# A change to a kernel

A Trainium2 kernel in raw Bass. Each change is traced through the code before it is run; then its result is given, and at the end why.

## The inputs

From the reference program:

~~~python
kernel_name = 'mk_seq_postln_d2_jaxref_r8_1ad02a'
~~~

The reference program's inputs, by name, type and shape:

~~~text
L0_attn_x: float32 [4, 512, 256]
L0_attn_Wq: float32 [256, 256]
L0_attn_Wk: float32 [256, 256]
L0_attn_Wv: float32 [256, 256]
L0_attn_Wo: float32 [256, 256]
L0_attn_Wb: float32 [256, 16]
L0_ffn_amp_w: float32 [256, 256]
L0_ffn_amp_b: float32 [256]
L0_ffn_ph_w: float32 [256, 256]
L0_ffn_ph_b: float32 [256]
L0_ffn_ent_w: float32 [2, 256, 1024]
L0_ffn_ent_b: float32 [2, 1024]
L0_ffn_ent_pw: float32 [2, 1024, 256]
L0_ffn_ent_pb: float32 [2, 256]
L0_ffn_path_w: float32 [2, 2, 256, 256]
L0_ffn_path_b: float32 [2, 2, 256]
L0_ffn_phase: float32 [2, 2, 256]
L0_ffn_ln3_g: float32 [2, 256]
L0_ffn_ln3_b: float32 [2, 256]
L0_ffn_ln4_g: float32 [2, 256]
L0_ffn_ln4_b: float32 [2, 256]
L1_attn_c_attn_w: float32 [288, 256]
L1_attn_c_attn_b: float32 [288]
L1_attn_c_proj_w: float32 [256, 256]
L1_attn_c_proj_b: float32 [256]
L1_ffn_Wg: float32 [256, 8]
L1_ffn_W: float32 [8, 256, 256]
L1_ffn_b: float32 [8, 256]
~~~

## The kernel

This version passes the check below. Parts that the changes do not touch are left out, as marked.

~~~python
# ... lines 1 to 3 stand in the diff
from concourse import mybir
ALU = mybir.AluOpType
ACT = mybir.ActivationFunctionType
# ... lines 7 to 12 stand in the diff
KD = D // P
R = 32
NT = N // R
G4 = 4
NG = NT // G4
# ... lines 18 to 21 left out
SLOT = 32
NGRP = B * HG
E = 8
PI = float(np.pi)
# ... lines 26 to 30 left out
    def sem(name):
        held.append(nc.alloc_semaphore(prefix + name))
        return held[-1]
    return sem
def bcast(ap, dims):
    return bass.AP(tensor=ap.tensor, offset=ap.offset, ap=[list(ap.ap[0])] + [list(d) for d in dims])
def rows_bcast(dram, offset, n):
    return bass.AP(tensor=dram.tensor, offset=dram.offset + offset, ap=[[0, P], [1, n]])
def heads_stored(eng, g, i):
    eng.wait_ge(g.q_st[i], 16 * NG // 2)
    eng.wait_ge(g.k_st[i], 16 * 4 * NG // 2)
def phase_qkv(nc, g):
    with ExitStack() as ctx:
        sb = lambda n, s, d=F32: ctx.enter_context(nc.sbuf_tensor(n, s, d))
        sem = semaphores(nc, ctx, "")
        WC = 3 * D + H
        w = sb("l0_wqkvb", [P, KD, WC])
        xT = sb("l0_xT", [P, G4, KD, P])
# ... lines 49 to 55 left out
        ld_x, ld_w, ld_i, ld_c = [sem(f"x_loaded{q}") for q in range(NG)], sem("w_loaded"), sem("identity_loaded"), sem("rope_loaded")
# ... lines 57 to 62 left out
        ps = g.ps
# ... lines 64 to 70 left out
        def _(sp):
            def load_x(q):
                for b in range(B):
                    sp.dma_start(g.X[R * b:R * b + R, G4 * q:G4 * q + G4, :], x_d[b, P * q:P * q + P].rearrange("(c i) d -> i c d", i=R)).then_inc(ld_x[q], 16)
            sp.dma_start(g.idf[:, :], g.ident_d).then_inc(ld_i, 16)
            load_x(0)
            load_x(1)
            sp.dma_start(cosT[:, :, :], g.cos_d).then_inc(ld_c, 16)
            sp.dma_start(sinT[:, :, :], g.sin_d).then_inc(ld_c, 16)
            load_x(2)
            load_x(3)
            for q in range(NG):
                if q == LAST:
                    sp.wait_ge(beta_ok, 2 * NG)
# ... lines 85 to 91 left out
        def _(act):
# ... lines 93 to 95 left out
            def transposed(c):
# ... lines 97 to 99 left out
                nc.scalar.copy(xT[:, c % G4, :, :], ps[:, c % 2, 0:KD * P].rearrange("p (k m) -> p k m", k=KD)).then_inc(xT_sb, 1)
            def rows(c):
# ... lines 102 to 104 left out
                nc.scalar.copy(qk[:, c % 8, :], ps[:, 2 + c % 2, :]).then_inc(qk_sb, 1)
            def k_operands(c):
                q, o = c // G4, c % G4 * R
                act.wait_ge(kT_ps, c + 1)
                nc.scalar.copy(g.KT[:, :, c, :], ps[:, 6, :].rearrange("p (g m) -> p g m", g=HG)).then_inc(kk_sb, 1)
                if q >= 2 and c % G4 == 0:
                    act.wait_ge(g.k_st[q % 2], 16 * 4 * (q // 2))
                nc.scalar.copy(QKT[q % 2][:, 4:8, :, o:o + R], ps[:, 6, :].rearrange("p (x b i) -> p x b i", x=4, b=B)).then_inc(kk_sb, 1)
            def exp(q):
                be = g.beta[:, q * G4:(q + 1) * G4, :]
                act.wait_ge(v_sb, (q + 1) * G4)
                nc.scalar.activation(be, be, ACT.Exp, scale=-1.0).then_inc(bexp, 1)
# ... lines 117 to 120 left out
            def k_rows(q):
                act.wait_ge(kn_ok, q + 1)
                nc.scalar.copy(g.VK[:, q * G4:(q + 1) * G4, :, HD:2 * HD], g.KBP[:, q * G4:(q + 1) * G4, :, 0:HD]).then_inc(kr_ok, 1)
# ... lines 124 to 159 left out
        def _(dve):
# ... lines 161 to 188 left out
            def beta_steps(q):
                be = g.beta[:, q * G4:(q + 1) * G4, :]
# ... lines 191 to 287 left out
def phase_delta(nc, g):
    ps = g.ps
    UW = g.KT
    NV, NB2 = 4, 2 * NT
    with ExitStack() as both:
        sb = lambda n, s, d=F32: both.enter_context(nc.sbuf_tensor(n, s, d))
        VA = g.VK[:, :, :, :].rearrange("p c h e -> p (c h e)")[:, 0:NV * 2 * N].rearrange("p (v f j q b e) -> p v f j q b e", v=NV, f=2, j=4, q=2, b=B)
        VC = sb("v_new_and_ones", [P, 2, H, 2 * HD])
        IS = sb("eye_and_state", [P, 2, 2, B, HD])
# ... lines 297 to 299 left out
def delta_blocks(nc, g, ps, UW, VC, IS, eye, own):
    with ExitStack() as ctx:
        sb = lambda n, s, d=F32: ctx.enter_context(nc.sbuf_tensor(n, s, d))
        sem = semaphores(nc, ctx, "")
# ... lines 304 to 478 left out
def delta_scan(nc, g, ps, UW, VA, VC, IS, eye, own, NV, NB2):
    with ExitStack() as ctx:
        sem = semaphores(nc, ctx, "")
        mask_ld, ones_ok = sem("mask_loaded"), sem("ones_rows")
        g.maskq = g.forever.enter_context(nc.sbuf_tensor("mask_q_rows", [P, N], F32, side="right"))
        g.QS, g.KS = (g.ring.enter_context(nc.sbuf_tensor(n, [P, g.NS, HG, N], F32, side="right")) for n in ("q_heads", "kb_heads"))
# ... lines 485 to 509 left out
        def _(dve):
            def state(s, f):
# ... lines 512 to 514 left out
                st = IS[:, f, :, :, :].rearrange("p q b e -> p (q b e)")
# ... lines 516 to 591 left out
def phase_attention(nc, g, name, OT, QT, KT, streamed, max_row, va):
    with ExitStack() as ctx:
        sb = lambda n, s, d=F32: ctx.enter_context(nc.sbuf_tensor(f"{name}_{n}", s, d))
        sem = semaphores(nc, ctx, f"{name}_")
        ps = g.ps
# ... lines 597 to 600 left out
        zero_ok, row_ps, row_ok = sem("max_rows_zeroed"), sem("score_rows_psum"), sem("row_unit_done")
# ... lines 602 to 617 left out
        def _(pe):
# ... lines 619 to 662 left out
            pe.wait_ge(zero_ok, 1)
# ... lines 664 to 680 left out
        def _(dve):
            nc.vector.memset(mx[:, :, :, :], 0.0).then_inc(zero_ok, 1)
            dve.wait_ge(zero_ok, 1)
            for n, (G, u) in enumerate(ROW_ORDER):
                b, gq = G // HG, G % HG
                dve.wait_ge(row_ps, n + 1)
                if u < UNITS:
# ... lines 688 to 694 left out
                    last.then_inc(row_ok, 1)
                else:
                    if G >= 2:
                        dve.wait_ge(e_ps, 2 * UNITS * (G - 1))
                    nc.vector.tensor_tensor(QM[:, G % 2, :], QT(b, gq), ps[:, row_bank(G, UNITS, 0), :], ALU.add).then_inc(row_ok, 1)
        @block.scalar
        def _(act):
            def out_group(G):
                b, gq = G // HG, G % HG
                act.wait_ge(pv_ok, G + 1)
                nc.scalar.copy(OT[:, gq, :, R * b:R * b + R], ps[:, PV_BANK, :].rearrange("p (c i) -> p c i", c=NT)).then_inc(ot_sb, 1)
# ... lines 706 to 726 left out
class LayerNorm:
    def __init__(self, nc, ctx, name, eps):
        self.nc = nc
        sb = lambda n, s: ctx.enter_context(nc.sbuf_tensor(f"{name}_{n}", s, F32))
        sem = semaphores(nc, ctx, f"{name}_")
        self.eps = eps
        self.st, self.mv, self.sd, self.rs = sb("stats", [P, 4, 6]), sb("mean_var", [P, 4, 2]), sb("std", [P, 4, 1]), sb("rstd", [P, 4, 1])
        self.nm, self.nm_ok = sb("neg_mean_rstd", [P, 4, 1]), sem("neg_mean_rstd_ok")
        self.st_ok, self.mv_ok, self.sd_ok, self.rs_ok, self.y_ok = sem("stats_ok"), sem("mean_var_ok"), sem("std_ok"), sem("rstd_ok"), sem("normalized")
    def stats(self, dve, n, x):
        nc, s = self.nc, n % 4
        if n >= 4:
            dve.wait_ge(self.y_ok, n - 3)
        nc.vector.bn_stats(self.st[:, s, :], x).then_inc(self.st_ok, 1)
    def mean_var(self, dve, n):
        dve.wait_ge(self.st_ok, n + 1)
        self.nc.vector.bn_aggr(self.mv[:, n % 4, :], self.st[:, n % 4, :]).then_inc(self.mv_ok, 1)
    def std(self, act, n):
        act.wait_ge(self.mv_ok, n + 1)
        if n >= 4:
            act.wait_ge(self.rs_ok, n - 3)
        self.nc.scalar.activation(self.sd[:, n % 4, :], self.mv[:, n % 4, 1:2], ACT.Sqrt, bias=self.eps).then_inc(self.sd_ok, 1)
    def rstd(self, dve, n):
        dve.wait_ge(self.sd_ok, n + 1)
        self.nc.vector.reciprocal(self.rs[:, n % 4, :], self.sd[:, n % 4, :]).then_inc(self.rs_ok, 1)
    def shift(self, dve, n):
        s = n % 4
        dve.wait_ge(self.rs_ok, n + 1)
        self.nc.vector.scalar_tensor_tensor(out=self.nm[:, s, :], in0=self.mv[:, s, 0:1], scalar=-1.0, in1=self.rs[:, s, :],
                                            op0=ALU.mult, op1=ALU.mult).then_inc(self.nm_ok, 1)
    def apply_act(self, act, n, out, x):
        s = n % 4
        act.wait_ge(self.nm_ok, n + 1)
        self.nc.scalar.activation(out, x, ACT.Identity, scale=self.rs[:, s, :], bias=self.nm[:, s, :]).then_inc(self.y_ok, 1)
    def apply(self, dve, n, out, x):
        s = n % 4
        dve.wait_ge(self.rs_ok, n + 1)
        self.nc.vector.tensor_scalar(out, x, self.mv[:, s, 0:1], self.rs[:, s, :], ALU.subtract, ALU.mult).then_inc(self.y_ok, 1)
def phase_out_proj(nc, g, OT):
    with ExitStack() as ctx:
        sb = lambda n, s, d=F32: ctx.enter_context(nc.sbuf_tensor(f"l1p_{n}", s, d))
        sem = semaphores(nc, ctx, "l1p_")
        ps = g.ps
        W, bias = g.cpT, g.cpb
# ... lines 771 to 776 stand in the diff
        LAG = 7
# ... lines 778 to 787 stand in the diff
                if c >= 2:
                    pe.wait_ge(on_ok, c - 1)
                for q in range(HG):
                    last = nc.tensor.transpose(ps[:, c % 2, q * P:(q + 1) * P], OT[:, q, c, :], g.idf[:, :])
                last.then_inc(o_ps, 1)
            def headsT(c):
                pe.wait_ge(on_ok, c + 1)
                if c >= 2:
                    pe.wait_ge(t_sb, c - 1)
                for k in range(KD):
                    last = nc.tensor.transpose(ps[:, 2 + c % 2, k * P:(k + 1) * P], on[:, c % 2, k * P:(k + 1) * P], g.idf[:, :])
                last.then_inc(t_ps, 1)
            def project(c):
                pe.wait_ge(t_sb, c + 1)
                if c >= 2:
                    pe.wait_ge(u_ok, c - 1)
                for k in range(KD):
                    last = nc.tensor.matmul(ps[:, 4 + c % 2, 0:D], onT[:, c % 2, k, :], W[:, k, :], start=(k == 0), stop=(k == KD - 1))
                last.then_inc(y_ps, 1)
            def xpose(c):
                pe.wait_ge(ln.y_ok, c + 1)
# ... lines 809 to 815 stand in the diff
                    pe.wait_ge(gate_ld, 16)
                pe.wait_ge(x_sb, c + 1)
                for k in range(KD):
                    last = nc.tensor.matmul(ps[:, 7, c * E:(c + 1) * E], g.xTm[:, c, k, :], g.Wg[:, k, :], start=(k == 0), stop=(k == KD - 1))
# ... lines 820 to 822 left out
            for c in range(NT + LAG):
# ... lines 824 to 831 left out
                if c > LAG:
                    logits(c - LAG - 1)
            logits(NT - 1)
        @block.vector
        def _(dve):
            def heads(c):
                dve.wait_ge(o_ps, c + 1)
                if c >= 2:
                    dve.wait_ge(t_ps, c - 1)
                v = ps[:, c % 2, :].rearrange("p (h e) -> p h e", h=H)
                nc.vector.reciprocal(rec[:, c % 2, :], v[:, :, HD]).then_inc(rec_ok, 1)
                dve.wait_ge(rec_ok, c + 1)
                nc.vector.tensor_tensor(on[:, c % 2, :].rearrange("p (h e) -> p h e", h=H), v[:, :, 0:HD],
                                        bcast(rec[:, c % 2, :], [[1, H], [0, HD]]), ALU.mult).then_inc(on_ok, 1)
            def residual(c):
                dve.wait_ge(y_ps, c + 1)
                dve.wait_ge(b_ok, c + 1)
                nc.vector.tensor_tensor(g.X[:, c, :], g.X[:, c, :], ps[:, 4 + c % 2, 0:D], ALU.add).then_inc(u_ok, 1)
            for c in range(NT + 4):
                if c < NT:
                    heads(c)
                if 4 <= c:
                    ln.rstd(dve, c - 4)
                if 2 <= c < NT + 2:
                    residual(c - 2)
                if 4 <= c:
                    ln.shift(dve, c - 4)
                if 2 <= c < NT + 2:
                    dve.wait_ge(u_ok, c - 1)
                    ln.stats(dve, c - 2, g.X[:, c - 2, :])
                    ln.mean_var(dve, c - 2)
        @block.scalar
        def _(act):
            for c in range(NT + LAG):
                if c < NT:
                    act.wait_ge(t_ps, c + 1)
                    if c >= 2:
                        act.wait_ge(y_ps, c - 1)
                    nc.scalar.copy(onT[:, c % 2, :, :], ps[:, 2 + c % 2, 0:KD * P].rearrange("p (k m) -> p k m", k=KD)).then_inc(t_sb, 1)
# ... lines 871 to 877 stand in the diff
        @block.gpsimd
# ... lines 879 to 884 stand in the diff
        for q in range(2):
            sp.dma_start(g.pw[:, l, q, :, :], d["L0_ffn_path_w"][l, q].rearrange("(k p) n -> p k n", p=P)).then_inc(g.path_ld, 16)
    sp.dma_start(g.Wap[:, :, 0:D], d["L0_ffn_amp_w"].rearrange("(k p) n -> p k n", p=P)).then_inc(g.ffn_ld, 16)
    sp.dma_start(g.Wap[:, :, D:], d["L0_ffn_ph_w"].rearrange("(k p) n -> p k n", p=P)).then_inc(g.ffn_ld, 16)
    sp.dma_start(g.bap[:, 0:D], rows_bcast(d["L0_ffn_amp_b"], 0, D)).then_inc(g.ffn_ld, 16)
    sp.dma_start(g.bap[:, D:], rows_bcast(d["L0_ffn_ph_b"], 0, D)).then_inc(g.ffn_ld, 16)
    for x, n in enumerate(("ln4_g", "ln4_b")):
        sp.dma_start(g.gb_last[:, x, :], rows_bcast(d["L0_ffn_" + n], D, D)).then_inc(g.ffn_ld, 16)
VECS = [("phase", 8), ("path_b", 8), ("ent_b", 16), ("ln3_g", 4), ("ln4_g", 4), ("ln3_b", 4), ("ln4_b", 4), ("ent_pb", 4)]
VEC0 = {n: sum(w for _, w in VECS[:i]) for i, (n, _) in enumerate(VECS)}
NVEC = sum(w for _, w in VECS)
def load_early_ffn_weights(sp, g):
    d = g.d
    for n, w in VECS:
        v = d["L0_ffn_" + n]
        sp.dma_start(g.vec_rows[VEC0[n]:VEC0[n] + w, :], bass.AP(tensor=v.tensor, offset=v.offset, ap=[[P, w], [1, P]])).then_inc(g.early_ld, 16)
# ... lines 901 to 908 left out
def phase_proj_weights(nc, g, OT):
    KF = 4 * D // P
    with ExitStack() as ctx:
        sb = lambda n, s, d=F32: ctx.enter_context(nc.sbuf_tensor(f"l0p_{n}", s, d))
        sem = semaphores(nc, ctx, "l0p_")
        ps = g.ps
        W = sb("wo", [P, KD, D])
        rec, on, onT = sb("inv_sum", [P, 2, H]), sb("heads", [P, 2, D]), sb("headsT", [P, 2, KD, P])
# ... lines 917 to 926 left out
        o_ps, rec_ok, on_ok, t_ps, t_sb, y_ps, u_ok = (sem("rows_psum"), sem("inv_sum_ok"), sem("heads_ok"), sem("headsT_psum"), sem("headsT_sbuf"), sem("proj_psum"), sem("residual_added"))
        wo_ld, w_ps, w_free, mod_st, sin_ok, path_st, fold_st = (sem("wo_loaded"), sem("weight_step_psum"), [sem(f"weight_bank_read{i}") for i in range(2)], sem("modulation"),
                                                               sem("sines"), sem("path_weights"), sem("folded"))
        mean_st, slot_ok, quad_st, const_ok = sem("weight_means"), sem("bias_slots"), sem("quadratics"), sem("constants")
        ln = LayerNorm(nc, ctx, "l0p", g.eps[:, 0:1])
# ... lines 932 to 947 left out
        def _(pe):
# ... lines 949 to 954 left out
            def project(c):
                if c == 0:
                    pe.wait_ge(wo_ld, 16)
                pe.wait_ge(t_sb, c + 1)
                if c >= 2:
                    pe.wait_ge(u_ok, c - 1)
                for k in range(KD):
                    last = nc.tensor.matmul(ps[:, 4 + c % 2, 0:D], onT[:, c % 2, k, :], W[:, k, :], start=(k == 0), stop=(k == KD - 1))
                last.then_inc(y_ps, 1)
            def tile(c):
                if c + 1 < NT:
                    rows(c + 1)
                pe.wait_ge(on_ok, c + 1)
                if c >= 2:
                    pe.wait_ge(t_sb, c - 1)
                for k in range(KD):
                    last = nc.tensor.transpose(ps[:, 2 + c % 2, k * P:(k + 1) * P], on[:, c % 2, k * P:(k + 1) * P], g.idf[:, :])
                last.then_inc(t_ps, 1)
                if c:
                    project(c - 1)
# ... lines 975 to 978 left out
            def columns():
                pe.wait_ge(g.early_ld, 16 * EARLY_LOADS)
                nc.tensor.transpose(bank("cols")[:, 0:NVEC], g.vec_rows[0:NVEC, :], g.idf[0:NVEC, 0:NVEC]).then_inc(w_ps, 1)
# ... lines 982 to 993 left out
            def ent_product(l, m):
# ... lines 995 to 999 left out
                nc.tensor.matmul(o[:, m * P:(m + 1) * P], g.idf[:, :], g.idf[:, :], start=False, stop=True).then_inc(w_ps, 1)
# ... lines 1001 to 1127 left out
        def _(dve):
# ... lines 1129 to 1136 left out
            def tile(c):
                if 4 <= c:
                    ln.rstd(dve, c - 4)
                if 2 <= c < NT + 2:
                    dve.wait_ge(y_ps, c - 1)
                    nc.vector.tensor_tensor(g.X[:, c - 2, :], g.X[:, c - 2, :], ps[:, 4 + c % 2, 0:D], ALU.add).then_inc(u_ok, 1)
                if c < NT:
                    heads(c)
                if 4 <= c:
                    ln.shift(dve, c - 4)
                if 2 <= c < NT + 2:
                    dve.wait_ge(u_ok, c - 1)
                    ln.stats(dve, c - 2, g.X[:, c - 2, :])
                    ln.mean_var(dve, c - 2)
# ... lines 1151 to 1157 left out
            def step(ins):
                n[0] += 1
                ins.then_inc(mod_st, 1)
                dve.wait_ge(mod_st, n[0])
# ... lines 1162 to 1227 left out
            def slots():
# ... lines 1229 to 1281 left out
            def tile(c):
                if c < NT:
                    act.wait_ge(t_ps, c + 1)
                    if c >= 2:
                        act.wait_ge(y_ps, c - 1)
                    nc.scalar.copy(onT[:, c % 2, :, :], ps[:, 2 + c % 2, 0:KD * P].rearrange("p (k m) -> p k m", k=KD)).then_inc(t_sb, 1)
                if 3 <= c < NT + 3:
                    ln.std(act, c - 3)
                if 5 <= c:
                    ln.apply_act(act, c - 5, g.X[:, c - 5, :], g.X[:, c - 5, :])
# ... lines 1292 to 1374 left out
def phase_ffn(nc, g):
    with ExitStack() as ctx:
        sb = lambda n, s, d=F32: ctx.enter_context(nc.sbuf_tensor(f"ffn_{n}", s, d))
        sem = semaphores(nc, ctx, f"ffn_")
        ps = g.ps
# ... lines 1380 to 1382 left out
        xT = sb("xT", [P, 4, KD, P])
# ... lines 1384 to 1387 left out
        t_ps, t_sb, z_ps, z_ok, sg_ok, ar_ok, sn_ok, h0_ok, c_ok = (sem("T_psum"), sem("T_sbuf"), sem("z_psum"), sem("z_rows"), sem("sigmoid_tanh"),
                                                                  sem("sine_args"), sem("sines"), sem("h0_rows"), sem("const"))
        m_ps, sq_ok, ie_ok, ch_ok, sr_ok = sem("products_psum"), sem("squares_summed"), sem("inner_products_sbuf"), [sem(f"deviation_sums{q}") for q in range(NG)], sem("deviation_roots")
        y_ps, y_sq, s4_ok, r4_ok, hz_ok, xb_ok, fx_ok = (sem("y_psum"), sem("y_squares"), sem("std4_ok"), sem("rstd4_ok"), sem("h_rows"), sem("x_plus_beta"), sem("x_plus_h"))
        ln = LayerNorm(nc, ctx, "ffnln", g.eps[:, 0:1])
# ... lines 1393 to 1598 left out
        def _(dve):
# ... lines 1600 to 1625 left out
                def step(ins):
                    n[0] += 1
                    ins.then_inc(ch_ok[q], 1)
                    if n[0] not in (1, 5, 13, 14):
                        dve.wait_ge(ch_ok[q], n[0])
# ... lines 1631 to 1653 left out
            def last_rows(c):
                dve.wait_ge(s4_ok, c + 1)
                nc.vector.reciprocal(rs[:, c:c + 1], sd[:, c:c + 1]).then_inc(r4_ok, 1)
# ... lines 1657 to 1660 left out
                nc.vector.tensor_tensor(g.X[:, c, :], g.X[:, c, :], U[:, c, :], ALU.add).then_inc(fx_ok, 1)
# ... lines 1662 to 1664 left out
            def shift(c):
                ln.rstd(dve, c)
                ln.shift(dve, c)
# ... lines 1668 to 1696 left out
        def _(pool):
            for c in range(NT):
                pool.wait_ge(t_ps, T_AT["x", c] + 1)
                nc.gpsimd.tensor_tensor(g.X[:, c, :], g.X[:, c, :], g.gb_last[:, 1, :], ALU.add).then_inc(xb_ok, 1)
            pool.wait_ge(h0_ok, NG)
            nc.gpsimd.memset(g.wq[:, :, :, :, :], 0.0).then_inc(w_pad, 1)
V_ROW = HD + 1
def load_l1_qkv(sp, g):
# ... lines 1705 to 1710 left out
    cb = d["L1_attn_c_attn_b"]
    sp.dma_start(g.qk_bias[:, :], g.slot_one_d).then_inc(g.l1_ld, 16)
    sp.wait_ge(g.l1_ld, 16 * 5)
    for j in range(4):
        for x in range(HG + 1):
            o = HD * (4 * x + j) if x < HG else D
            sp.dma_start(g.qk_bias[SLOT * j:SLOT * j + HD, x:x + 1], bass.AP(tensor=cb.tensor, offset=o, ap=[[1, HD], [1, 1]])).then_inc(g.l1_ld, 16)
    for s in range(2):
        r = SLOT * s + V_ROW
        sp.dma_start(g.qk_bias[r:r + HD // 2, HG:HG + 1], bass.AP(tensor=cb.tensor, offset=D + HD + HD // 2 * s, ap=[[1, HD // 2], [1, 1]])).then_inc(g.l1_ld, 16)
    sp.dma_start(g.cpb[:, :], rows_bcast(d["L1_attn_c_proj_b"], 0, D)).then_inc(g.l1_ld, 16)
L1_LOADS = 5 + 4 * (HG + 1) + 3
def phase_l1_qkv(nc, g):
    with ExitStack() as ctx:
        sem = semaphores(nc, ctx, f"l1q_")
        ps = g.ps
        q_ps, q_sb, v_ps, v_ok, one = sem("qT_psum"), sem("qT_sbuf"), sem("v_psum"), sem("v_ok"), sem("ones")
# ... lines 1728 to 1730 left out
        def _(pe):
# ... lines 1732 to 1738 left out
            for u, (b, x) in enumerate(UNIT):
# ... lines 1740 to 1747 left out
        def _(act):
            for u, (b, x) in enumerate(UNIT):
                act.wait_ge(q_ps, u + 1)
                dst = g.QT1[:, x, b, :] if x < HG else g.KT1[:, b, :]
                nc.scalar.activation(dst, ps[:, 4 + u % 2, :], ACT.Identity, bias=g.qk_bias[:, x:x + 1]).then_inc(q_sb, 1)
        @block.vector
        def _(dve):
            nc.vector.memset(g.VA1[:, :, HD:2 * HD], 1.0).then_inc(one, 1)
            for b in range(B):
# ... lines 1757 to 1889 stand in the diff
        g.eps = sb("epsilons", [P, 2])
        g.NS = 2
        g.q_st, g.k_st = ([ctx.enter_context(nc.semaphore(f"{n}_heads_stored{i}")) for i in range(2)] for n in ("q", "k"))
        g.beta_st = ctx.enter_context(nc.semaphore("beta_stored"))
        g.heads_ld = [ctx.enter_context(nc.semaphore(f"heads_loaded{i}")) for i in range(B)]
# ... lines 1895 to 1898 left out
        with ExitStack() as c2:
            sb2 = lambda n, s, d=F32: c2.enter_context(nc.sbuf_tensor(n, s, d))
# ... lines 1901 to 1919 left out
        g.l1_ld, g.ffn_ld, g.path_ld, g.early_ld = (ctx.enter_context(nc.semaphore(n)) for n in ("l1_params_loaded", "ffn_params_loaded", "path_weights_loaded", "ent_weights_loaded"))
        with ExitStack() as c2:
            sb2 = lambda n, s, d=F32: c2.enter_context(nc.sbuf_tensor(n, s, d))
# ... lines 1923 to 1930 left out
            with ExitStack() as raw:
                g.pw = raw.enter_context(nc.sbuf_tensor("path_w", [P, 2, 2, KD, D], F32))
                phase_proj_weights(nc, g, OT)
            if upto <= 3:
                return
# ... lines 1936 to 1942 stand in the diff
            sb2 = lambda n, s, d=F32: c2.enter_context(nc.sbuf_tensor(n, s, d))
            OT = sb2("l1_heads_out", [P, HG, NT, P])
            with ExitStack() as c3:
                g.QT1 = c3.enter_context(nc.sbuf_tensor("l1_q_heads", [P, HG, B, N], F32, side="right"))
# ... lines 1947 to 1952 stand in the diff
        phase_moe(nc, g)
def consts():
    low = np.float32(-3e38)
    q, k = np.arange(P)[:, None], np.arange(P)[None, :]
    slot = np.arange(P)[:, None] % SLOT
    col, own = np.arange(HD)[None, :], np.arange(2 * B * HD)[None, :]
    inv = (1.0 / (np.float32(10000.0) ** (np.arange(0, HD, 2, dtype=np.float32) / np.float32(HD)))).astype(np.float32)
    th = (np.arange(N, dtype=np.float32)[:, None] * inv).astype(np.float32)
    cos, sin = np.cos(th), np.sin(th)
    lay = lambda a: np.ascontiguousarray(np.tile(a.reshape(NT, R, HD).transpose(1, 0, 2), (B, 1, 1)), dtype=np.float32)
    return {
        "ident": np.eye(P, dtype=np.float32),
# ... lines 1965 to 1970 stand in the diff
    }
_INS = ["L0_attn_x", "L0_attn_Wq", "L0_attn_Wk", "L0_attn_Wv", "L0_attn_Wo", "L0_attn_Wb", "L0_ffn_amp_w", "L0_ffn_amp_b",
        "L0_ffn_ph_w", "L0_ffn_ph_b", "L0_ffn_ent_w", "L0_ffn_ent_b", "L0_ffn_ent_pw", "L0_ffn_ent_pb", "L0_ffn_path_w",
        "L0_ffn_path_b", "L0_ffn_phase", "L0_ffn_ln3_g", "L0_ffn_ln3_b", "L0_ffn_ln4_g", "L0_ffn_ln4_b",
        "L1_attn_c_attn_w", "L1_attn_c_attn_b", "L1_attn_c_proj_w", "L1_attn_c_proj_b", "L1_ffn_Wg", "L1_ffn_W", "L1_ffn_b"]
def build(nc, arrays, upto=99):
    g = Ctx()
# ... lines 1978 to 1989 stand in the diff
    from concourse.bass_utils import run_bass_kernel_spmd as _run
    nc = _bacc.Bacc("TRN2", target_bir_lowering=False, num_devices=1)
    arrays = {n: np.ascontiguousarray(inputs[n]) for n in _INS}
    arrays.update(consts())
# ... lines 1994 to 1996 left out
~~~

## The check

Each version is built for the chip and then run in the instruction-level simulator with its race detector on. The run must end, and the outputs must be finite and agree with the reference within bounds. A version can fail by a data race, a semaphore race, a deadlock, NaN or inf, wrong values, a read of memory that it has not written, or a refusal by the build. The simulator fills memory that was never written with NaN and refuses most reads of bytes that still belong to an earlier tile.

## Change 1, to the kernel above

~~~diff
--- before.py
+++ after.py
@@ -1,3 +1,4 @@
+import itertools
 from contextlib import ExitStack
 import numpy as np
 import concourse.bass as bass
@@ -7,6 +8,7 @@
 AX = mybir.AxisListType
 F32 = mybir.dt.float32
 BF16 = mybir.dt.bfloat16
+I32 = mybir.dt.int32
 P = 128
 B, N, D, H = 4, 512, 256, 16
 HD = D // H
@@ -771,6 +773,7 @@
         rec, on, onT = sb("inv_sum", [P, 2, H]), sb("heads", [P, 2, D]), sb("headsT", [P, 2, KD, P])
         o_ps, rec_ok, on_ok, t_ps, t_sb, y_ps, u_ok, b_ok = (sem("rows_psum"), sem("inv_sum_ok"), sem("heads_ok"), sem("headsT_psum"), sem("headsT_sbuf"),
                                                            sem("proj_psum"), sem("residual_added"), sem("bias_added"))
+        zero, zero_ok = sb("zeros", [P, ZW]), sem("zeros_ok")
         gate_ld, x_ps, x_sb = sem("gate_loaded"), sem("xT_psum"), sem("xT_sbuf")
         ln = LayerNorm(nc, ctx, "l1p", g.eps[:, 0:1])
         block = ctx.enter_context(nc.Block())
@@ -778,10 +781,15 @@
         @block.sync
         def _(sp):
             sp.dma_start(g.Wg[:, :, :], g.d["L1_ffn_Wg"].rearrange("(k p) n -> p k n", p=P)).then_inc(gate_ld, 16)
-            sp.dma_start(g.be[:, :], g.d["L1_ffn_b"]).then_inc(g.we_ld, 16)
+            sp.dma_start(g.route[:, :], g.route_d).then_inc(g.route_ld, 16)
+            sp.dma_start(g.be[:, :, :], bass.AP(tensor=g.d["L1_ffn_b"].tensor, offset=g.d["L1_ffn_b"].offset, ap=[[E * D, 1], [1, E * D]])).then_inc(g.we_ld, 16)
             for e in range(E):
                 sp.dma_start(g.We[:, :, e, :], g.d["L1_ffn_W"][e].rearrange("(k p) n -> p k n", p=P)).then_inc(g.we_ld, 16)
+            sp.wait_ge(zero_ok, 1)
+            for i in range(NZERO):
+                sp.dma_start(bass.AP(tensor=g.sorted_d.tensor, offset=g.sorted_d.offset + i * P * ZW, ap=[[ZW, P], [1, ZW]]), zero[:, :]).then_inc(g.zero_st, 16)
             sp.wait_ge(gate_ld, 16)
+            sp.wait_ge(g.zero_st, 16 * NZERO)
         @block.tensor
         def _(pe):
             def rows(c):
@@ -809,7 +817,7 @@
                 if c:
                     pe.wait_ge(x_sb, c)
                 for k in range(KD):
-                    last = nc.tensor.transpose(ps[:, 6, k * P:(k + 1) * P], g.X[:, c, k * P:(k + 1) * P], g.idf[:, :])
+                    last = nc.tensor.transpose(ps[:, 6, k * P:(k + 1) * P], g.XR[:, c, k * P:(k + 1) * P], g.idf[:, :])
                 last.then_inc(x_ps, 1)
             def logits(c):
                 if c == 0:
@@ -871,7 +879,7 @@
                 if 3 <= c < NT + 3:
                     ln.std(act, c - 3)
                 if 5 <= c < NT + 5:
-                    ln.apply_act(act, c - 5, g.X[:, c - 5, :], g.X[:, c - 5, :])
+                    ln.apply_act(act, c - 5, g.XR[:, c - 5, 0:D], g.X[:, c - 5, :])
                 if c >= LAG:
                     act.wait_ge(x_ps, c - LAG + 1)
                     nc.scalar.copy(g.xTm[:, c - LAG, :, :], ps[:, 6, 0:KD * P].rearrange("p (k m) -> p k m", k=KD)).then_inc(x_sb, 1)
@@ -879,6 +887,8 @@
         def _(pool):
             for c in range(NT):
                 nc.gpsimd.tensor_tensor(g.X[:, c, :], g.X[:, c, :], bias[:, :], ALU.add).then_inc(b_ok, 1)
+                if c == 3:
+                    nc.gpsimd.memset(zero[:, :], 0.0).then_inc(zero_ok, 1)
 def load_ffn_weights(sp, g):
     d = g.d
     for l in range(2):
@@ -1757,133 +1767,174 @@
                 dve.wait_ge(v_ps, b + 1)
                 src = ps[:, 6 + b % 2, :].rearrange("p (t s e) -> p t s e", t=4, s=4)[:, :, 0:2, V_ROW:V_ROW + HD // 2]
                 nc.vector.tensor_copy(g.VA1[:, 4 * b:4 * b + 4, 0:HD].rearrange("p t (s e) -> p t s e", s=2), src).then_inc(v_ok, 1)
+NTS = NT + E - 1
+XW = D + 2
+LOADS = [(t, 1) for t in range(4)] + [(t, 2) for t in range(4, 12, 2)] + [(12, 4), (16, 4), (20, 3)]
+NZERO = 6
+ZW = NTS * XW // NZERO
+ROUTE = list(itertools.accumulate((0, NT, E * E, NTS, NT, P)))
 def phase_moe(nc, g):
     with ExitStack() as ctx:
         sb = lambda n, s, d=F32: ctx.enter_context(nc.sbuf_tensor(f"moe_{n}", s, d))
         sem = semaphores(nc, ctx, f"moe_")
         ps = g.ps
-        We, Wg, be = g.We, g.Wg, g.be
-        xT = g.xTm
-        lg, pr, rk, cb = sb("logits", [P, NT, E]), sb("exps", [P, NT, E]), sb("rank", [P, NT, E]), sb("combine", [P, NT, E])
-        mxl, sm, first = sb("neg_max", [P, NT]), sb("inv_sum", [P, NT]), sb("first_rank", [P, NT])
-        cT = sb("combineT", [E, NT, P])
-        order = sb("order", [P, E])
-        NB = 4
-        acc = sb("acc", [P, NB, D])
-        or_ok, gt, ex_ok, cb_ok, ct_ps, ct_sb, b_ps, y_ps, a_ok = (
-            sem("order_ok"), sem("gate_steps"), sem("exps_ok"), sem("combine_ok"),
-            sem("combineT_psum"), sem("combineT_sbuf"), sem("bias_psum"), sem("expert_psum"), sem("accumulated"))
-        st = g.out_stored
+        We, be, XR, rt = g.We, g.be, g.XR, g.route
+        lim, below, tile_no, row_no, before = (rt[:, ROUTE[i]:ROUTE[i + 1]] for i in range(5))
+        lg, pr, oh = sb("logits", [P, NT, E]), sb("exps", [P, NT, E]), sb("choice", [P, NT, E])
+        mxl, sm, first = sb("max", [P, NT]), sb("sum", [P, NT]), sb("first_rank", [P, NT])
+        cs, cm, tl, tm, st, en = (sb("tile_choices", [P, E]), sb("over_limit", [P, E, NT]), sb("tiles", [P, E]), sb("tiles_below", [P, E, E]), sb("first_tile", [P, E]), sb("end_tile", [P, E]))
+        pf, pos, slot = sb("slots", [P, NT, E]), sb("slot", [P, NT]), sb("slot_int", [P, NT], I32)
+        te, expert = sb("tiles_past", [P, NTS, E]), sb("tile_expert", [P, NTS], I32)
+        ef = sb("tile_expert_f", [P, NTS])
+        order, ones = sb("order", [P, E]), sb("ones", [P, P])
+        xs, row = sb("sorted_rows", [P, NTS, XW]), sb("row_int", [P, NTS], I32)
+        xT, yo = sb("sorted_T", [P, 2, KD, P]), sb("out_rows", [P, 4, D])
+        or_ok, gt, ex_ok, id_ok, pre_ps, cnt_ps, slot_ok, expert_ok = (sem("order_ok"), sem("gate_steps"), sem("exps_ok"), sem("row_numbers"), sem("before_psum"), sem("count_psum"),
+                                                                      sem("slots_ok"), sem("experts_ok"))
+        sorted_st, x_ld = sem("rows_sorted"), [sem(f"sorted_loaded{i}") for i in range(len(LOADS))]
+        t_ps, t_sb, y_ps, u_ok, row_ok = sem("sortedT_psum"), sem("sortedT_sbuf"), sem("expert_psum"), sem("residual_added"), sem("row_int_ok")
+        out_st = g.out_stored
         ln = LayerNorm(nc, ctx, "moeln", g.eps[:, 0:1])
         block = ctx.enter_context(nc.Block())
-        NE2 = E // 2
-        YB = [2, 3, 4, 5, 6, 7]
-        NA = E + 1
+        load_of = [i for i, (t0, n) in enumerate(LOADS) for _ in range(n)]
         @block.sync
         def _(sp):
-            for c in range(NT):
-                sp.wait_ge(ln.y_ok, c + 1)
-                for b in range(B):
-                    sp.dma_start(g.out[b, c * R:(c + 1) * R, :], g.X[R * b:R * b + R, c, :]).then_inc(st, 16)
-            sp.wait_ge(st, 16 * B * NT)
+            sp.wait_ge(sorted_st, 16 * NT)
+            for i, (t0, n) in enumerate(LOADS):
+                if i % 2 == 0:
+                    sp.dma_start(xs[:, t0:t0 + n, :], g.sorted_d[t0 * P:(t0 + n) * P].rearrange("(t p) n -> p t n", p=P)).then_inc(x_ld[i], 16)
+            for i in range(4):
+                sp.wait_ge(out_st[i], 16 * ((NTS + 3 - i) // 4))
         @block.tensor
         def _(pe):
-            def experts(c):
-                for e2 in range(NE2):
-                    n = c * NE2 + e2
-                    if n == len(YB) - 1:
-                        pe.wait_ge(gt, 1)
-                    if n >= len(YB):
-                        m, r = (n - len(YB)) // NE2, (n - len(YB)) % NE2
-                        pe.wait_ge(a_ok, NA * m + 1 + 2 * (r + 1))
-                    for k in range(KD):
-                        last = nc.tensor.matmul(ps[:, YB[n % len(YB)], :], xT[:, c, k, :], We[:, k, 2 * e2:2 * e2 + 2, :].rearrange("p e n -> p (e n)"),
-                                                start=(k == 0), stop=(k == KD - 1))
-                    last.then_inc(y_ps, 1)
-            def biases(c):
-                if c >= 2:
-                    pe.wait_ge(a_ok, NA * (c - 2) + 1)
-                nc.tensor.matmul(ps[:, c % 2, 0:D], cT[:, c, :], be[:, :], start=True, stop=True).then_inc(b_ps, 1)
+            pe.wait_ge(gt, 6)
+            pe.wait_ge(or_ok, E + 1)
+            nc.tensor.matmul(ps[:, 0, 0:NT * E], before, oh[:, :, :].rearrange("p c e -> p (c e)"), start=True, stop=False)
+            for c in range(NT - 1):
+                last = nc.tensor.matmul(ps[:, 0, (c + 1) * E:NT * E], ones[:, :], bcast(oh[:, c, :], [[0, NT - 1 - c], [1, E]]), start=False, stop=(c == NT - 2))
+            last.then_inc(pre_ps, 1)
+            pe.wait_ge(gt, 7)
+            nc.tensor.matmul(ps[:, 1, 0:E], ones[:, :], cs[:, :], start=True, stop=True).then_inc(cnt_ps, 1)
+            pe.wait_ge(expert_ok, 1)
             pe.wait_ge(g.we_ld, 16 * (1 + E))
-            experts(0)
-            pe.wait_ge(cb_ok, 1)
-            for q in range(NG):
-                if q >= 2:
-                    pe.wait_ge(ct_sb, q - 1)
-                for j in range(G4):
-                    last = nc.tensor.transpose(ps[0:E, q % 2, j * P:(j + 1) * P], cb[:, q * G4 + j, :], g.idf[:, :])
-                last.then_inc(ct_ps, 1)
-            pe.wait_ge(ct_sb, NG)
-            biases(0)
-            for c in range(1, NT):
-                biases(c)
-                experts(c)
+            def sortedT(t):
+                pe.wait_ge(x_ld[load_of[t]], 16)
+                if t == 0:
+                    pe.wait_ge(slot_ok, 1)
+                if t >= 2:
+                    pe.wait_ge(t_sb, t - 1)
+                for k in range(KD):
+                    last = nc.tensor.transpose(ps[:, 2 + t % 2, k * P:(k + 1) * P], xs[:, t, k * P:(k + 1) * P], g.idf[:, :])
+                last.then_inc(t_ps, 1)
+            def product(t):
+                e = pe.value_load(expert[0:1, t:t + 1], min_val=0, max_val=E - 1)
+                pe.wait_ge(t_sb, t + 1)
+                if t >= 2:
+                    pe.wait_ge(u_ok, t - 1)
+                for k in range(KD):
+                    nc.tensor.matmul(ps[:, 4 + t % 2, 0:D], xT[:, t % 2, k, :], We[:, k, bass.ds(e, 1), :].rearrange("p e n -> p (e n)"), start=(k == 0), stop=False)
+                nc.tensor.matmul(ps[:, 4 + t % 2, 0:D], ones[0:1, :], be[0:1, bass.ds(e, 1), :].rearrange("p e n -> p (e n)"), start=False, stop=True).then_inc(y_ps, 1)
+            sortedT(0)
+            for t in range(NTS):
+                if t + 1 < NTS:
+                    sortedT(t + 1)
+                product(t)
         @block.scalar
         def _(act):
             act.wait_ge(gt, 3)
             nc.scalar.activation(pr[:, :, :], lg[:, :, :], ACT.Exp).then_inc(ex_ok, 1)
-            for q in range(NG):
-                act.wait_ge(ct_ps, q + 1)
-                nc.scalar.copy(cT[:, q * G4:(q + 1) * G4, :], ps[0:E, q % 2, :].rearrange("p (c m) -> p c m", c=G4)).then_inc(ct_sb, 1)
-            for c in range(NT):
-                ln.std(act, c)
+            act.wait_ge(sorted_st, 16 * NT)
+            for i, (t0, n) in enumerate(LOADS):
+                if i % 2:
+                    act.dma_start(xs[:, t0:t0 + n, :], g.sorted_d[t0 * P:(t0 + n) * P].rearrange("(t p) n -> p t n", p=P)).then_inc(x_ld[i], 16)
+            for t in range(NTS + 3):
+                if t < NTS:
+                    act.wait_ge(t_ps, t + 1)
+                    if t >= 2:
+                        act.wait_ge(y_ps, t - 1)
+                    nc.scalar.copy(xT[:, t % 2, :, :], ps[:, 2 + t % 2, 0:KD * P].rearrange("p (k m) -> p k m", k=KD)).then_inc(t_sb, 1)
+                if 1 <= t <= NTS:
+                    ln.std(act, t - 1)
+                if 3 <= t:
+                    s = t - 3
+                    if s >= 4:
+                        act.wait_ge(out_st[s % 4], 16 * (s // 4))
+                    ln.apply_act(act, s, yo[:, s % 4, :], xs[:, s, 0:D])
         @block.gpsimd
         def _(pool):
             for e in range(E):
                 nc.gpsimd.memset(order[:, e:e + 1], float(E - e)).then_inc(or_ok, 1)
+            nc.gpsimd.memset(ones[:, :], 1.0).then_inc(or_ok, 1)
+            pool.wait_ge(g.route_ld, 16)
+            nc.gpsimd.tensor_copy(XR[:, :, D + 1], row_no).then_inc(id_ok, 1)
+            pool.wait_ge(g.zero_st, 16 * NZERO)
+            pool.wait_ge(gt, 9)
+            pool.wait_ge(id_ok, 1)
+            pool.wait_ge(slot_ok, 1)
+            for c in range(NT):
+                nc.gpsimd.indirect_dma_start(out=g.sorted_d, out_offset=bass.IndirectOffsetOnAxis(ap=slot[:, c:c + 1], axis=0), in_=XR[:, c, :], in_offset=None,
+                                             bounds_check=NTS * P - 1, oob_is_err=False).then_inc(sorted_st, 16)
+            for t in range(NTS):
+                pool.wait_ge(ln.y_ok, t + 1)
+                pool.wait_ge(row_ok, t + 1)
+                nc.gpsimd.indirect_dma_start(out=g.out.rearrange("b n d -> (b n) d"), out_offset=bass.IndirectOffsetOnAxis(ap=row[:, t:t + 1], axis=0), in_=yo[:, t % 4, :], in_offset=None,
+                                             bounds_check=B * N - 1, oob_is_err=False).then_inc(out_st[t % 4], 16)
         @block.vector
         def _(dve):
             per_tile = lambda t: bcast(t[:, :], [[1, NT], [0, E]])
+            n = [0]
+            def step(ins):
+                n[0] += 1
+                ins.then_inc(gt, 1)
+                dve.wait_ge(gt, n[0])
             dve.wait_ge(g.logits_ps, 1)
-            nc.vector.tensor_copy(lg[:, :, :], ps[:, 7, 0:NT * E].rearrange("p (c e) -> p c e", c=NT)).then_inc(gt, 1)
-            dve.wait_ge(gt, 1)
-            nc.vector.tensor_reduce(mxl[:, :], lg[:, :, :], AX.X, ALU.max).then_inc(gt, 1)
-            dve.wait_ge(gt, 2)
-            nc.vector.tensor_tensor(lg[:, :, :], lg[:, :, :], per_tile(mxl), ALU.subtract).then_inc(gt, 1)
-            dve.wait_ge(gt, 3)
+            step(nc.vector.tensor_copy(lg[:, :, :], ps[:, 7, 0:NT * E].rearrange("p (c e) -> p c e", c=NT)))
+            step(nc.vector.tensor_reduce(mxl[:, :], lg[:, :, :], AX.X, ALU.max))
+            step(nc.vector.tensor_tensor(lg[:, :, :], lg[:, :, :], per_tile(mxl), ALU.subtract))
             dve.wait_ge(or_ok, E)
-            nc.vector.scalar_tensor_tensor(out=rk[:, :, :], in0=lg[:, :, :], scalar=0.0, in1=bcast(order[:, :], [[0, NT], [1, E]]),
-                                           op0=ALU.is_equal, op1=ALU.mult).then_inc(gt, 1)
-            dve.wait_ge(gt, 4)
-            nc.vector.tensor_reduce(first[:, :], rk[:, :, :], AX.X, ALU.max).then_inc(gt, 1)
-            dve.wait_ge(gt, 5)
-            nc.vector.tensor_tensor(rk[:, :, :], rk[:, :, :], per_tile(first), ALU.is_equal).then_inc(gt, 1)
+            step(nc.vector.scalar_tensor_tensor(out=oh[:, :, :], in0=lg[:, :, :], scalar=0.0, in1=bcast(order[:, :], [[0, NT], [1, E]]), op0=ALU.is_equal, op1=ALU.mult))
+            step(nc.vector.tensor_reduce(first[:, :], oh[:, :, :], AX.X, ALU.max))
+            step(nc.vector.tensor_tensor(oh[:, :, :], oh[:, :, :], per_tile(first), ALU.is_equal))
+            step(nc.vector.tensor_reduce(cs[:, :], oh[:, :, :].rearrange("p c e -> p e c"), AX.X, ALU.add))
             dve.wait_ge(ex_ok, 1)
-            nc.vector.tensor_reduce(sm[:, :], pr[:, :, :], AX.X, ALU.add).then_inc(gt, 1)
-            dve.wait_ge(gt, 7)
-            nc.vector.reciprocal(sm[:, :], sm[:, :]).then_inc(gt, 1)
-            dve.wait_ge(gt, 8)
-            nc.vector.tensor_tensor(cb[:, :, :], rk[:, :, :], per_tile(sm), ALU.mult).then_inc(cb_ok, 1)
-            dve.wait_ge(cb_ok, 1)
-            def add(c):
-                s = c % NB
-                dve.wait_ge(b_ps, c + 1)
-                if c >= NB:
-                    dve.wait_ge(ln.y_ok, c - NB + 1)
-                nc.vector.tensor_tensor(acc[:, s, :], g.X[:, c, :], ps[:, c % 2, 0:D], ALU.add).then_inc(a_ok, 1)
-                for e in range(E):
-                    n = c * NE2 + e // 2
-                    if e % 2 == 0:
-                        dve.wait_ge(y_ps, n + 1)
-                    dve.wait_ge(a_ok, NA * c + e + 1)
-                    nc.vector.scalar_tensor_tensor(out=acc[:, s, :], in0=ps[:, YB[n % len(YB)], (e % 2) * D:(e % 2 + 1) * D], scalar=cb[:, c, e:e + 1],
-                                                   in1=acc[:, s, :], op0=ALU.mult, op1=ALU.add).then_inc(a_ok, 1)
-                dve.wait_ge(a_ok, NA * (c + 1))
-                ln.stats(dve, c, acc[:, s, :])
-            def normalize(c):
-                ln.rstd(dve, c)
-                ln.apply(dve, c, g.X[:, c, :], acc[:, c % NB, :])
-            for c in range(NT):
-                add(c)
-                ln.mean_var(dve, c)
-                if c:
-                    normalize(c - 1)
-            normalize(NT - 1)
+            step(nc.vector.tensor_reduce(sm[:, :], pr[:, :, :], AX.X, ALU.add))
+            step(nc.vector.reciprocal(XR[:, :, D], sm[:, :]))
+            dve.wait_ge(cnt_ps, 1)
+            dve.wait_ge(g.route_ld, 16)
+            step(nc.vector.tensor_tensor(cm[:, :, :], bcast(ps[:, 1, 0:E], [[1, E], [0, NT]]), bcast(lim, [[0, E], [1, NT]]), ALU.is_gt))
+            step(nc.vector.tensor_reduce(tl[:, :], cm[:, :, :], AX.X, ALU.add))
+            step(nc.vector.tensor_tensor(tm[:, :, :], bcast(tl[:, :], [[0, E], [1, E]]), below.rearrange("p (e x) -> p e x", e=E), ALU.mult))
+            step(nc.vector.tensor_reduce(st[:, :], tm[:, :, :], AX.X, ALU.add))
+            dve.wait_ge(pre_ps, 1)
+            step(nc.vector.scalar_tensor_tensor(out=pf[:, :, :], in0=bcast(st[:, :], [[0, NT], [1, E]]), scalar=float(P), in1=ps[:, 0, 0:NT * E].rearrange("p (c e) -> p c e", c=NT),
+                                                op0=ALU.mult, op1=ALU.add))
+            step(nc.vector.tensor_tensor(pf[:, :, :], pf[:, :, :], oh[:, :, :], ALU.mult))
+            step(nc.vector.tensor_reduce(pos[:, :], pf[:, :, :], AX.X, ALU.add))
+            nc.vector.tensor_copy(slot[:, :], pos[:, :]).then_inc(slot_ok, 1)
+            step(nc.vector.tensor_tensor(en[:, :], st[:, :], tl[:, :], ALU.add))
+            step(nc.vector.tensor_tensor(te[:, :, :], bcast(tile_no, [[1, NTS], [0, E]]), bcast(en[:, :], [[0, NTS], [1, E]]), ALU.is_ge))
+            step(nc.vector.tensor_reduce(ef[:, :], te[:, :, :], AX.X, ALU.add))
+            nc.vector.tensor_scalar(expert[:, :], ef[:, :], float(E - 1), None, ALU.min).then_inc(expert_ok, 1)
+            for t in range(NTS + 2):
+                if t < NTS:
+                    dve.wait_ge(x_ld[load_of[t]], 16)
+                    nc.vector.tensor_scalar(row[:, t:t + 1], xs[:, t, D + 1:D + 2], -1.0, float(2 * B * N), ALU.mult, ALU.add).then_inc(row_ok, 1)
+                    dve.wait_ge(y_ps, t + 1)
+                    nc.vector.scalar_tensor_tensor(out=xs[:, t, 0:D], in0=ps[:, 4 + t % 2, 0:D], scalar=xs[:, t, D:D + 1], in1=xs[:, t, 0:D], op0=ALU.mult, op1=ALU.add).then_inc(u_ok, 1)
+                if 1 <= t <= NTS:
+                    ln.rstd(dve, t - 1)
+                if t < NTS:
+                    dve.wait_ge(u_ok, t + 1)
+                    ln.stats(dve, t, xs[:, t, 0:D])
+                if 1 <= t <= NTS:
+                    ln.shift(dve, t - 1)
+                if t < NTS:
+                    ln.mean_var(dve, t)
 def program(nc, g, upto=99):
     with ExitStack() as ctx:
         sb = lambda n, s, d=F32: ctx.enter_context(nc.sbuf_tensor(n, s, d))
         g.ps = ctx.enter_context(nc.psum_tensor("psum", [P, 8, 512], F32))
-        g.out_stored = ctx.enter_context(nc.semaphore("output_stored"))
+        g.out_stored = [ctx.enter_context(nc.semaphore(f"output_stored{i}")) for i in range(4)]
         g.X = sb("x_rows", [P, NT, D])
         g.idf = sb("identity", [P, P])
         g.forever = ctx
@@ -1936,7 +1987,8 @@
             phase_ffn(nc, g)
             if upto <= 4:
                 return
-        g.We, g.Wg, g.be = sb("expert_w", [P, KD, E, D]), sb("gate_w", [P, KD, E]), sb("expert_b", [E, D])
+        g.We, g.Wg = sb("expert_w", [P, KD, E, D]), sb("gate_w", [P, KD, E])
+        g.route_ld, g.zero_st = ctx.enter_context(nc.semaphore("routing_consts_loaded")), ctx.enter_context(nc.semaphore("sorted_zeroed"))
         g.we_ld, g.logits_ps = ctx.enter_context(nc.semaphore("expert_weights_loaded")), ctx.enter_context(nc.semaphore("logits_psum"))
         g.xTm = g.rows32k[:, 0:NT * KD * P].rearrange("p (c k m) -> p c k m", c=NT, k=KD)
         with ExitStack() as c2:
@@ -1947,6 +1999,7 @@
                 g.KT1 = c3.enter_context(nc.sbuf_tensor("l1_k_heads", [P, B, N], F32, side="right"))
                 phase_l1_qkv(nc, g)
                 phase_attention(nc, g, "l1", OT, lambda b, gq: g.QT1[:, gq, b, :], lambda b, gq: g.KT1[:, b, :], False, HD, lambda b, kb, h: g.VA1[:, 4 * b + kb, :])
+            g.XR, g.route, g.be = (ctx.enter_context(nc.sbuf_tensor(n, s, F32, side="right")) for n, s in (("rows_and_choice", [P, NT, XW]), ("routing_consts", [P, ROUTE[-1]]), ("expert_b", [1, E, D])))
             phase_out_proj(nc, g, OT)
             if upto <= 5:
                 return
@@ -1965,6 +2018,8 @@
         "maskq": np.concatenate([np.zeros((P, N - P), np.float32), np.where(k > q, low, np.float32(0))], 1),
         "chain": np.concatenate([np.where(slot == col, 1, 0), np.where(slot >= HD, -1, 0),
                                  np.where((q // R == own // HD % B) & (q % R // CH == own // (B * HD)), 1, 0)], 1).astype(np.float32),
+        "route": np.concatenate([np.tile(P * np.arange(NT), (P, 1)), np.tile(np.tril(np.ones((E, E)), -1).reshape(1, -1), (P, 1)), np.tile(np.arange(NTS), (P, 1)),
+                                 2 * B * N - (N * (q // R) + R * np.arange(NT)[None, :] + q % R), q < k], 1).astype(np.float32),
         "ones": np.ones((1, N), np.float32),
         "slot_one": np.tile((np.arange(P)[:, None] % SLOT == HD) & (np.arange(HG + 1)[None, :] == HG), 1).astype(np.float32),
         "cos": lay(np.concatenate([cos, cos], 1)), "sin": lay(np.concatenate([-sin, sin], 1)),
@@ -1978,12 +2033,13 @@
     d = {n: nc.dram_tensor(f"in_{n}_dram", a.shape, mybir.dt.from_np(a.dtype), kind="ExternalInput").ap() for n, a in arrays.items()}
     g.x_in, g.Wq, g.Wk, g.Wv, g.Wo, g.Wb = (d[n] for n in _INS[:6])
     g.d = d
-    g.ident_d, g.maskq_d, g.slot_one_d, g.chain_d, g.ones_d, g.cos_d, g.sin_d = (d[n] for n in ("ident", "maskq", "slot_one", "chain", "ones", "cos", "sin"))
+    g.ident_d, g.maskq_d, g.slot_one_d, g.chain_d, g.route_d, g.ones_d, g.cos_d, g.sin_d = (d[n] for n in ("ident", "maskq", "slot_one", "chain", "route", "ones", "cos", "sin"))
     g.out = nc.dram_tensor("out_0_dram", (B, N, D), F32, kind="ExternalOutput").ap()
     scratch = lambda n, s, t: nc.dram_tensor(n, s, t, kind="Internal").ap()
     g.heads_d = scratch("heads_scratch", (2, P, HG * B * N), F32)
     g.gram_d, g.inv_d = scratch("gram_scratch", (2, P, 2, NT * P), F32), scratch("inverse_scratch", (2, P, CH * P), F32)
     g.beta_d = scratch("beta_scratch", (P, NT * H), F32)
+    g.sorted_d = scratch("sorted_scratch", (NTS * P, XW), F32)
     program(nc, g, upto)
 def kernel(**inputs):
     import concourse.bacc as _bacc
~~~

### Trace

1. Hunks in order.
 - Head: adds `itertools` and `I32`.
 - `phase_out_proj`: adds `zero` [128, ZW] and `zero_ok`; SP now loads `g.route` (`route_ld`), loads `g.be` as [1, 8, 256] (`we_ld`), and issues NZERO stores of zeros into `sorted_d` (`zero_st`).
 - `xpose` and `apply_act`: go through `g.XR` instead of `g.X`. Pool memsets `zero` at c == 3.
 - `phase_moe`: rewritten as sort, scatter, per-tile expert product, LayerNorm and scatter out. It uses banks 0 (prefix), 1 (counts), 2/3 (transposes), 4/5 (products) and 7 (logits).
 - `program`: four `out_stored` semaphores; `XR`, `route` and `be` on the right side.
 - `consts` and `build`: the `route` constant and the `sorted_d` scratch.

2. Constants. NTS = 16 + 8 - 1 = 23 and XW = 258. NTS*XW = 5934, and ZW = 989 exactly. Six stores of 128*989 cover 759552 elements, which equals 2944*258. ROUTE = [0, 16, 80, 103, 119, 247]; the constant concatenates widths 16, 64, 23, 16, 128 in that order. LOADS covers 4 + 8 + 4 + 4 + 3 = 23 tiles in 11 loads. All agree.

3. Is the routing arithmetic right? `cm` counts k with count > 128k, which is ceil(count/128); at most 23 tiles in total. `below` row e has ones for x < e, so `st` is the first tile. `before` holds q < k, so the first matmul gives, at row m, the choices in earlier rows of the same column tile. The 15 `ones` matmuls add earlier tiles' totals to columns (c+1)*8 onward, with `start=False` in bank 0 after one `start=True`. `pf` = 128*st + prefix, masked by `oh`. Padded rows hold 0, so `row` = 4096, above 2047, and the bounds check drops it. Real rows hold 4096 - idx and recover idx. Unused tiles reach 8 and are clamped to 7. Their rows are zero and normalise to finite values. The values hold.

4. The `gt` numbers: 1 copy, 2 max, 3 subtract, 4 rank, 5 first, 6 choice, 7 `cs`, 8 `sm`, 9 reciprocal into `XR[:, :, D]`. ACT waits 3, PE waits 6 and then 7, Pool waits 9. Each matches its producer. `or_ok` reaches 8 after the `order` memsets and 9 after `ones`; one engine increments it in order.

5. Zeroing. SP waits `zero_ok` before the six stores, and Pool in the next phase runs `pool.wait_ge(g.zero_st, 16 * NZERO)` before any scatter. The end of the SP block also waits 96, so `zero` is not released under a store. Closed.

6. Who orders the reads of `g.route`? The write is `sp.dma_start(g.route[:, :], g.route_d).then_inc(g.route_ld, 16)` in `phase_out_proj`. That SP block ends with waits on `gate_ld` and `zero_st` only. So the load may still be open, as far as semaphores say, when `phase_moe` begins.
 - Pool reads `row_no` after `pool.wait_ge(g.route_ld, 16)`.
 - DVE reads `lim`, `below` and `tile_no` after `dve.wait_ge(g.route_ld, 16)`.
 - PE reads `before` = columns 119 to 247 of `route` as the stationary operand of its first matmul. Its waits are `pe.wait_ge(gt, 6)` and `pe.wait_ge(or_ok, E + 1)`.

7. Does either PE wait carry `route_ld` transitively? `gt` 6 follows DVE steps 1 to 6, whose waits are `logits_ps` and `or_ok` >= 8; DVE's own wait on `route_ld` comes after `cnt_ps`, which PE increments later. `or_ok` = 9 comes from the `ones` memset, which stands before Pool's wait on `route_ld`. Neither carries it.

8. Could the block boundary or SP's later wait close it? The boundary orders the engines' instructions; SP has only issued the route load. `zero_st` at 96 belongs to later DMAs on the same queue. The Trainium skill, on DMA, says placing dependent transfers on one queue or engine is no substitute for the completion semaphore, and that completion is not FIFO per issuing engine. It also says that each semaphore write is strongly ordered behind earlier writes of its SDMA engine. Route and zero transfers both span 128 partitions, hence 16 engines, so on silicon the zero completion may in practice imply the route data. That is an argument from transfer shape; no wait expresses it, and a detector that works by semaphores may see an unordered write and read. The other cross-block load, `we_ld`, is waited for by PE itself. So this one read stands open.

9. The PE/ACT/DVE pipeline. `sortedT(t)` waits `t_sb` >= t-1, so bank 2 + t%2 is free. `product(t)` waits `u_ok` >= t-1, and ACT's copy waits `y_ps` >= t-1. At t = 2 these need copy 0, residual 0 and product 0. At t = 22 they need number 20. DVE overwrites `xs[:, t, 0:D]` only after `y_ps` >= t+1, which follows the transpose through `t_ps` and `t_sb`. No cycle: ACT's `std(t-1)` needs only DVE's iteration t-1, and DVE's `rstd(t-1)` in iteration t follows it.

10. Output. `yo` slot s%4 is reused after `out_st[s % 4]` >= 16*(s//4); at s = 4 that is 16, and only one store per semaphore can be open. The final waits are 6, 6, 6 and 5 stores, matching tiles 0 to 22 modulo 4. `row` is guarded by `row_ok`. The scatters share `sorted_st`, but every waiter wants the full 256, and destinations are unique.

11. Operands. Each DVE instruction takes at most one PSUM input; Pool touches SBUF only. K = 1 operands `ones[0:1, :]` and `be[0:1, ...]` both start at partition 0. `g.be` is 3-D against a 2-D source of equal size, and the `bcast` moving operand is 3-D against a flat output; the printed lines do not show whether the builder objects. Space: QT1 and KT1 free 40960 bytes on the right before 25692 are taken, so growth there is covered; the remaining total cannot be formed.

12. Weighing. The sort, slot reuse and final counts hold. The one missing edge is PE's read of `before` against the route load, present on every schedule and met at the first PE instruction of the last phase. A detector that accepts queue order through `zero_st` would let it through; builder shape checks are a smaller risk. The forecast is a data race on `g.route`.

Verdict before the run: it fails with a data race (chance of passing: 36 in 100).

### Result

The version passed the check. It also gave the right result on a Trainium2 chip.

## Why change 1 passed

A near version failed with a semaphore race:

~~~text
SemaphoreRace: Activation (I-12774) waits for semaphore $100 output_stored >= 16, which can be met by Pool (I-12992) (incremented it to 16) and also by Pool (I-13007) (incremented it to 64): on hardware the wait may pass after either.
~~~

From that version to this one:

~~~diff
--- before.py
+++ after.py
@@ -1804,5 +1804,6 @@
                 if i % 2 == 0:
                     sp.dma_start(xs[:, t0:t0 + n, :], g.sorted_d[t0 * P:(t0 + n) * P].rearrange("(t p) n -> p t n", p=P)).then_inc(x_ld[i], 16)
-            sp.wait_ge(out_st, 16 * NTS)
+            for i in range(4):
+                sp.wait_ge(out_st[i], 16 * ((NTS + 3 - i) // 4))
         @block.tensor
         def _(pe):
@@ -1858,5 +1859,5 @@
                     s = t - 3
                     if s >= 4:
-                        act.wait_ge(out_st, 16 * (s - 3))
+                        act.wait_ge(out_st[s % 4], 16 * (s // 4))
                     ln.apply_act(act, s, yo[:, s % 4, :], xs[:, s, 0:D])
         @block.gpsimd
@@ -1878,5 +1879,5 @@
                 pool.wait_ge(row_ok, t + 1)
                 nc.gpsimd.indirect_dma_start(out=g.out.rearrange("b n d -> (b n) d"), out_offset=bass.IndirectOffsetOnAxis(ap=row[:, t:t + 1], axis=0), in_=yo[:, t % 4, :], in_offset=None,
-                                             bounds_check=B * N - 1, oob_is_err=False).then_inc(out_st, 16)
+                                             bounds_check=B * N - 1, oob_is_err=False).then_inc(out_st[t % 4], 16)
         @block.vector
         def _(dve):
@@ -1934,5 +1935,5 @@
         sb = lambda n, s, d=F32: ctx.enter_context(nc.sbuf_tensor(n, s, d))
         g.ps = ctx.enter_context(nc.psum_tensor("psum", [P, 8, 512], F32))
-        g.out_stored = ctx.enter_context(nc.semaphore("output_stored"))
+        g.out_stored = [ctx.enter_context(nc.semaphore(f"output_stored{i}")) for i in range(4)]
         g.X = sb("x_rows", [P, NT, D])
         g.idf = sb("identity", [P, P])
~~~

The easiest place to break was the reuse of `yo`, which has four slots, so up to four output scatters can be open at once.

In the near version all of them incremented one `out_st`, and ACT waited for `16 * (s - 3)`. At s = 4 that is 16. The message says Pool I-12992 (to 16) and Pool I-13007 (to 64) can each meet it; 64 is four stores' worth, so likely the first and fourth scatters. The Trainium skill on DMA gives the rule: the 16 engines finish independently, so a count shared by DMAs in flight can fill early, and each in-flight slot needs its own semaphore.

Here scatter t increments `out_st[t % 4]`. ACT waits `act.wait_ge(out_st[s % 4], 16 * (s // 4))` before `apply_act`, and Pool issues scatter s only after `ln.y_ok` reaches s + 1. So scatter s - 4 is complete before scatter s is issued, and each semaphore has one store open. SP's last waits cover 6, 6, 6 and 5 stores, 23 in all.

The result holds for the simulator and, separately, for the chip run reported. The near version on a chip: not run.

The trace in hindsight. Steps 6, 8 and 12 led to the wrong forecast over `before`: step 6 held that the route load may still be open when `phase_moe` begins, step 8 left the read open, and step 12 counted it as the one missing edge and forecast a data race from it. Step 8 said of the ordering through `zero_st` that "no wait expresses it". SP does end `phase_out_proj` with `sp.wait_ge(g.zero_st, 16 * NZERO)`, and the route load precedes the zero stores on SP.

The Trainium skill on DMA says a semaphore increment lands only after every earlier write from that SDMA engine, and that 128 partitions use all 16 engines. Both transfers have 128 partitions, so by that statement the full 96 implies on the chip that the route data has landed. The non-FIFO warning that step 8 used describes a later DMA on fewer engines than the earlier one. Queue order alone places a later write after an earlier read only where the same SDMA engine moves the bytes in both, and not after an earlier write, so it does not explain why the detector reported nothing on this read; no run isolates the reason.

Step 8 set down the shapes and the ordered increment; the race that step 12 forecast from there was not reported. Step 7 is right that neither PE wait carries `route_ld`. Step 10 closed the near version's fault correctly.

To carry over. When several DMAs can be open over ring slots, check that each slot has its own semaphore, or that every increment a wait does not count is ordered after that wait or after the increments it counts. For an HWDGE load, look for a wait on its own semaphore, or for a wait for the full count of a later DMA on the same queue that uses every engine of the load; that a later DMA is merely issued on the same queue does not order the earlier one's write.
